# A change to a kernel

A Trainium2 kernel in Tile. Each change is traced through the code before it is run; then its result is given, and at the end why.

## The inputs

From the reference program:

~~~python
kernel_name = 'mk_hybrid_d1_jaxref_r8_02cb15'
~~~

The reference program's inputs, by name, type and shape:

~~~text
L0_attn_a_x: float32 [2, 1024, 256]
L0_attn_a_w_qkv: float32 [256, 288]
L0_attn_a_b_qkv: float32 [288]
L0_attn_a_w_fc: float32 [256, 256]
L0_attn_a_b_fc: float32 [256]
L0_attn_b_Wq: float32 [256, 256]
L0_attn_b_Wk: float32 [256, 256]
L0_attn_b_Wv: float32 [256, 256]
L0_attn_b_Wo: float32 [256, 256]
L0_ffn_w12: float32 [8, 256, 256]
L0_ffn_w3: float32 [8, 256, 128]
L0_ffn_router_w: float32 [8, 256]
L0_ffn_expert_bias: float32 [8]
L0_ffn_sw1: float32 [1024, 256]
L0_ffn_sw2: float32 [1024, 256]
L0_ffn_sw3: float32 [256, 1024]
~~~

## The kernel

This version passes the check below. Parts that the changes do not touch are left out, as marked.

~~~python
from collections import deque
from contextlib import ExitStack
from functools import partial
import numpy as np
import concourse.bass as bass
import concourse.tile as tile
from concourse import mybir
from concourse.masks import make_identity
from concourse._compat import with_exitstack
F32 = mybir.dt.float32
I32 = mybir.dt.int32
AF = mybir.ActivationFunctionType
ALU = mybir.AluOpType
AX = mybir.AxisListType
P = 128
BATCH, SEQ, E = 2, 1024, 256
H, D = 16, 16
NG = 4
TB = 512
# ... lines 20 to 26 stand in the diff
ENGINES = {
    mybir.EngineType.PE,
    mybir.EngineType.DVE,
    mybir.EngineType.Activation,
    mybir.EngineType.Pool,
    mybir.EngineType.SP,
}
SLOPES = [0.5 ** (h * 8.0 / H) for h in range(1, H + 1)]
@with_exitstack
def tile_block(ctx: ExitStack, tc: tile.TileContext, a: dict, out: bass.AP):
    nc = tc.nc
    const = ctx.enter_context(tc.tile_pool(name="const", bufs=1))
    lnp = ctx.enter_context(tc.tile_pool(name="ln", bufs=3))
    ap = ctx.enter_context(tc.tile_pool(name="attn", bufs=2))
    dp = ctx.enter_context(tc.tile_pool(name="attn_dr", bufs=2, space=bass.MemoryType.DRAM))
    fp = ctx.enter_context(tc.tile_pool(name="ffn", bufs=2))
    pool = ctx.enter_context(tc.tile_pool(name="psum", bufs=1, space=bass.MemoryType.PSUM))
    xs = []
    for tb in range(NTB):
        t = const.tile([P, TB // P, E], F32, tag=f"x{tb}", name=f"x{tb}")
        nc.sync.dma_start(t, a["x"][tb * TB : (tb + 1) * TB, :].rearrange("(t p) d -> p t d", p=P))
        xs.append(t)
# ... lines 49 to 54 left out
    def attention_weights(s, eng):
        w = {}
        for n in ("wk", "wv"):
            src = a[f"{s}_{n}"]
            w[n] = load(f"{s}_{n}", [P, src.shape[0] // P, src.shape[1]], rows(src), eng)
        w["bias"] = load(f"{s}_bias", list(a[f"{s}_bias"].shape), a[f"{s}_bias"], eng)
        return w
    def load_over(w, n, eng):
        src = a[f"{'ab'[w]}_{n}"]
        t = const.tile([P, src.shape[0] // P, src.shape[1]], F32, tag=n, name=f"{'ab'[w]}_{n}")
# ... lines 65 to 72 left out
    w_r = load("router", [P, EC, NX], rows(a["router"]), nc.gpsimd)
    e_bias = load("ebias", [P, NX], a["ebias"].partition_broadcast(P), nc.gpsimd)
# ... lines 75 to 78 left out
    hidden_keys = const.tile([P, TB], F32, tag="hidden", name="hidden")
    nc.gpsimd.memset(hidden_keys, 0.0)
    nc.gpsimd.affine_select(
        out=hidden_keys[:, TB - P : TB],
        in_=hidden_keys[:, TB - P : TB],
        compare_op=ALU.is_ge,
        fill=NEG,
# ... lines 86 to 89 left out
    later_keys = const.tile([P, P], F32, tag="later", name="later")
    nc.gpsimd.memset(later_keys, 0.0)
    nc.gpsimd.affine_select(
        out=later_keys,
        in_=later_keys,
        compare_op=ALU.is_ge,
        fill=NEG,
        base=0,
        pattern=[[1, P]],
        channel_multiplier=-1,
    )
    lower = const.tile([P, NX, NX], F32, tag="lower", name="lower")
    nc.gpsimd.memset(lower, 1.0)
    nc.gpsimd.affine_select(
        out=lower, in_=lower, compare_op=ALU.is_gt, fill=0.0, base=0, pattern=[[1, NX], [-1, NX]], channel_multiplier=0
    )
    before = const.tile([P, P], F32, tag="before", name="before")
    nc.gpsimd.memset(before, 1.0)
    nc.gpsimd.affine_select(
        out=before, in_=before, compare_op=ALU.is_gt, fill=0.0, base=0, pattern=[[1, P]], channel_multiplier=-1
# ... lines 110 to 115 stand in the diff
    nc.gpsimd.iota(row_at, pattern=[[0, 1]], base=0, channel_multiplier=1, allow_small_or_imprecise_dtypes=True)
    sorted_x = [dp.tile([NT * P, E], F32, tag=f"sx{i}", name=f"sx{i}", bufs=1) for i in range(2)]
    sorted_y = [dp.tile([NT * P, E], F32, tag=f"sy{i}", name=f"sy{i}", bufs=1) for i in range(2)]
    zeros = hidden_keys[:, 0:E]
    for t in sorted_x:
        nc.gpsimd.dma_start(t.rearrange("(j p) d -> p j d", p=P), zeros.unsqueeze(1).broadcast_to([P, NT, E]))
    nc.gpsimd.tensor_scalar(w_3, w_3, 0.5, None, ALU.mult)
    ps = [pool.tile([P, 2, 512], F32, tag=f"ps{i}", name=f"ps{i}") for i in range(4)]
    pairs, halves = deque(range(4)), []
    def one():
        if not halves:
            n, _ = two()
            halves.extend([(n, 0), (n, 1)])
        n, j = halves.pop(0)
        return (n, j), ps[n][:, j, :]
    def free_one(at):
        halves.insert(0, at)
        n = at[0]
        if (n, 0) in halves and (n, 1) in halves:
            halves.remove((n, 0))
            halves.remove((n, 1))
            pairs.append(n)
    turns_of = [0] * 4
    def two():
        n = pairs.popleft()
        turns_of[n] += 1
        return n, ps[n]
    def alone(at, ins):
        n, j = at
        own = ins.ins.engine
        key = f"bank{n}_{turns_of[n]}_"
        tc.add_to_no_dep_group(f"{key}{j}_{own}", ins.ins)
        for e in (mybir.EngineType.PE, mybir.EngineType.DVE, mybir.EngineType.Activation):
            if e != own:
                tc.declare_no_dep(ins.ins, group=f"{key}{1 - j}_{e}", reason="another bank of the pair")
    vector = deque()
    queue = deque()
    fill = deque()
    moves = deque()
    later = []
    def after(steps, f):
        later.append([steps, f])
    def chain(*steps):
        def add(i):
            if i < len(steps):
                q, f, *us = steps[i]
                f = partial(run, i, f)
                q.append((us[0], f) if us else f)
        def run(i, f):
            f()
            add(i + 1)
        add(0)
    def layernorm_pieces(s, tb, xh):
        x = xs[tb]
        nt = TB // P
        st = lnp.tile([P, nt, 6], F32, tag="st", name=f"st{s}_{tb}")
        mv = lnp.tile([P, nt, 2], F32, tag="mv", name=f"mv{s}_{tb}")
        rstd = lnp.tile([P, nt], F32, tag="rstd", name=f"rstd{s}_{tb}")
        def stats(t):
            nc.vector.bn_stats(st[:, t, :], x[:, t, :])
            nc.vector.bn_aggr(mv[:, t, :], st[:, t, :])
        ve = lnp.tile([P, nt], F32, tag="ve", name=f"ve{s}_{tb}")
        tmp = lnp.tile([P, nt], F32, tag="tmp", name=f"tmp{s}_{tb}")
        def guess():
            nc.vector.tensor_scalar(ve, mv[:, :, 1], 1e-5, None, ALU.add)
            nc.vector.tensor_scalar(rstd.bitcast(I32), ve.bitcast(I32), 1, None, ALU.arith_shift_right)
            nc.vector.tensor_scalar(
                rstd.bitcast(I32), rstd.bitcast(I32), -1.0, float(0x5F3759DF), ALU.mult, ALU.add
            )
        def newton():
            nc.vector.scalar_tensor_tensor(tmp, ve, -0.5, rstd, ALU.mult, ALU.mult)
            nc.vector.tensor_tensor(tmp, tmp, rstd, ALU.mult)
            nc.vector.scalar_tensor_tensor(rstd, tmp, 1.5, rstd, ALU.add, ALU.mult)
        def apply(t):
            h = lnp.tile([P, E], F32, tag=f"xh{s % 2}", name=f"xh{s}_{tb}_{t}", bufs=8 if s % 2 else 4)
# ... lines 191 to 193 left out
            xh.append(h)
        r = [(0.55, partial(stats, t)) for t in range(nt)] + [(0.5, guess)] + [(0.5, newton)] * 3
        return r + [(0.25, partial(apply, t)) for t in range(nt)]
    xts, xhs, turning = {}, {}, []
    def turn(s, tb, c, xh):
        if c == 0:
            xts[s, tb] = lnp.tile([P, EC, TB], F32, tag=f"xt{s % 2}", name=f"xt{s}_{tb}", bufs=1 + s % 2)
        xt = xts[s, tb]
        n, pt = one()
        for t in range(TB // P):
            alone(n, nc.tensor.transpose(pt[:, t * P : (t + 1) * P], xh[t][:, c * P : (c + 1) * P], ident))
        if c == 0:
            alone(n, nc.vector.tensor_copy(xt[:, c, :], pt))
        else:
            alone(n, nc.scalar.copy(xt[:, c, :], pt))
        free_one(n)
    def normalize(s, tb, then):
        xh = xhs[s, tb] = []
        def turns():
            todo = [partial(turn, s, tb, c, xh) for c in range(EC)] + [then]
            if s % 2:
                queue.extend(todo)
            else:
                turning.append(((s // 2, tb, 0), todo))
        vector.extend(layernorm_pieces(s, tb, xh) + [(0.0, turns)])
    LAG = 10
    units = [(w, tb, g4) for w in range(2) for tb in range(NTB) for g4 in range(NG)]
    qs, ks, vs, maxima = {}, {}, {}, {}
    def multi_query(w):
        return w == 0
    def key_tile(w, tb, g4):
        return ks[w, tb, 0 if multi_query(w) else g4]
    def queries(w, tb, g4):
        n, pq = one()
        for c in range(EC):
            alone(n, nc.tensor.matmul(
                pq,
                ws[w]["wq"][:, c, g4 * P : (g4 + 1) * P],
                xts[2 * w, tb][:, c, :],
                start=(c == 0),
                stop=(c == EC - 1),
            ))
        at = g4 if multi_query(w) else g4 * 2 + tb % 2
        q = ap.tile([P, TB], F32, tag="q", name=f"q{w}{tb}{g4}", bufs=5)
        qs[w, tb, g4] = q
        alone(n, nc.scalar.activation(q, pq, AF.Identity, bias=ws[w]["bias"][:, at : at + 1], scale=D**-0.5))
        free_one(n)
    def keys(w, tb, g4):
        n, pk = one()
        for c in range(EC):
            alone(n, nc.tensor.matmul(
# ... lines 245 to 250 left out
        k = ap.tile([P, TB], F32, tag="k", name=f"k{w}{tb}{g4}", bufs=8)
        ks[w, tb, g4] = k
        nb = ws[w]["bias"].shape[1]
        alone(n, nc.scalar.activation(k, pk, AF.Identity, bias=ws[w]["bias"][:, nb - 1 : nb]))
        free_one(n)
        if not multi_query(w):
            cols = slice(tb % 2 * TB, (tb % 2 + 1) * TB)
            for j, r in enumerate((R_LO, R_HI)):
                nc.gpsimd.dma_start(k[r:P:32, :], a["ramp"][j, cols].partition_broadcast(4))
    def values(w, tb, k0, vb, nh):
        nk = TB // P
        if k0 == 0:
            v = ap.tile([P, nk, nh, D + 1], F32, tag=f"v{w}", name=f"v{w}{tb}", bufs=3)
# ... lines 264 to 268 left out
        for i in range(vb):
            kt = k0 + i
            for c in range(EC):
                alone(n, nc.tensor.matmul(
# ... lines 273 to 278 left out
        if multi_query(w):
            alone(n, nc.vector.tensor_tensor(
                v[:, :, 0, 0:D], pv[:, :, 0, :], bv.unsqueeze(1).broadcast_to([P, nk, D]), ALU.add
            ))
        else:
            alone(n, nc.vector.tensor_copy(v[:, k0 : k0 + vb, :, 0:D], pv))
        free_one(n)
    def pieces(w, tb, g4):
        r = [partial(queries, w, tb, g4)]
        if not multi_query(w) or g4 == 0:
            r.append(partial(keys, w, tb, g4))
        if g4 == 0:
            nh = 1 if multi_query(w) else H
            vb = min(TB // P, TB // (nh * D))
            r += [partial(values, w, tb, k0, vb, nh) for k0 in range(0, TB // P, vb)]
# ... lines 294 to 300 left out
    def max_scores(n, t, ck, pr):
        w, tb, g4 = units[n]
        if t == ck == pr == 0:
            maxima[n] = (
                ap.tile([P, NG, TB // P], F32, tag="nm", name=f"nm{n}", bufs=3),
                ap.tile([P, NG, TB // P], F32, tag="mx", name=f"mx{n}", bufs=3),
            )
        wd = (t + 1) * P if ck == tb % 2 else TB
        return heads(pr, qs[w, tb, g4], t * P, key_tile(w, tb - tb % 2 + ck, g4), 0, wd)
    def max_read(n, t, ck, pr, ns, pair):
        w, tb, g4 = units[n]
        nm, mx = maxima[n]
        if ck == tb % 2:
            wd = (t + 1) * P
            for j in range(2):
                h = 2 * pr + j
                junk = ap.tile([P, TB], F32, tag="junk", name=f"junk{n}_{t}_{h}", bufs=1)
                nc.vector.tensor_tensor_reduce(
                    junk[:, 0:wd],
                    pair[:, j, 0:wd],
                    hidden_keys[:, TB - wd : TB],
                    -1.0,
                    -NEG,
                    ALU.add,
                    ALU.min,
                    nm[:, h, t : t + 1],
                )
# ... lines 328 to 336 stand in the diff
        row = ap.tile([NG * 4, P], F32, tag="row", name=f"row{n}", bufs=1)
        alone(bank, nc.scalar.copy(row, pm))
        free_one(bank)
        nc.sync.dma_start(qs[w, tb, g4][R_SHIFT:P:32, :].rearrange("p (t i) -> p t i", i=P), row)
    def first_query(n, kb):
        return max(0, kb - 4 * (units[n][1] % 2)) * P
    def exp_scores(n, kb, pr):
        w, tb, g4 = units[n]
        k = key_tile(w, tb - tb % 2 + kb // 4, g4)
        return heads(pr, k, kb % 4 * P, qs[w, tb, g4], first_query(n, kb), TB)
    def exp_read(n, kb, pr, ns, pair, e):
        w, tb, g4 = units[n]
        c0 = first_query(n, kb)
        diagonal = kb >= 4 * (tb % 2)
        for j in range(2):
            if diagonal and not multi_query(w) and SLOPES[g4 * 4 + 2 * pr + j] * P > 80:
                blk = pair[:, j, c0 : c0 + P]
                nc.vector.tensor_tensor(blk, blk, later_keys, ALU.add)
        nc.scalar.activation(e[:, 2 * pr : 2 * pr + 2, c0:TB], pair[:, :, c0:TB], AF.Exp)
        pairs.append(ns)
        if diagonal:
            blk = e[:, 2 * pr : 2 * pr + 2, c0 : c0 + P]
            nc.gpsimd.affine_select(
# ... lines 360 to 362 left out
                fill=0.0,
# ... lines 364 to 368 left out
    def weigh(n, k0, es):
        w, tb, g4 = units[n]
        v = vs[w, tb - tb % 2 + k0 // 4]
        bank, av = one()
        for i, e in enumerate(es):
            c0 = first_query(n, k0 + i)
            for g in range(4):
                alone(bank, nc.tensor.matmul(
                    av[g * 32 : g * 32 + D + 1, c0:TB],
                    v[:, i, 0 if multi_query(w) else g4 * 4 + g, :],
                    e[:, g, c0:TB],
# ... lines 380 to 382 left out
        if k0 == 0:
            u = ap.tile([P, TB], F32, tag="u", name=f"u{n}", bufs=2)
            alone(bank, nc.scalar.copy(u, av))
            parts[n] = u
        else:
            u = parts[n]
            alone(bank, nc.vector.tensor_tensor(u, u, av, ALU.add))
        free_one(bank)
        if k0 == 4 * (tb % 2):
            gather(n, parts.pop(n))
    outs, done = {}, {}
    def gather(n, u):
        w, tb, g4 = units[n]
        if g4 % 2 == 0:
            outs[w, tb] = (
                ap.tile([P, TB], F32, tag="uc", name=f"uc{n}", bufs=3),
                ap.tile([P, TB], F32, tag="rb", name=f"rb{n}", bufs=2),
            )
        uc, rb = outs[w, tb]
        den = ap.tile([P, 16], F32, tag="den", name=f"den{n}", bufs=2)
# ... lines 403 to 407 left out
        after(2, partial(divide, n, den, uc, rb))
    def divide(n, den, uc, rb):
        w, tb, g4 = units[n]
        nc.vector.reciprocal(den, den)
        row = dp.tile([4, TB], F32, tag="dr", name=f"dr{n}", bufs=2)
# ... lines 413 to 416 left out
        if g4 % 2 == 1:
            after(2, partial(multiply, n, uc, rb))
    def multiply(n, uc, rb):
        w, tb, g4 = units[n]
        nc.gpsimd.tensor_tensor(uc, uc, rb, ALU.mult)
        done.setdefault((w, tb), []).append(uc)
        if g4 == NG - 1:
            for t in range(0, TB // P, 2):
                queue.append(partial(project, w, tb, t))
            queue.append(partial(start_ffn, w, tb))
            if (w, tb) == (0, NTB - 1):
                queue.append(partial(load_over, 1, "wo", nc.sync))
    def project(w, tb, t0):
        n, po = one()
        po = po.rearrange("p (k d) -> p k d", k=2)
        for k in range(2):
            for g in range(2):
                alone(n, nc.tensor.matmul(
                    po[:, k, :],
                    done[w, tb][g][:, (t0 + k) * P : (t0 + k + 1) * P],
                    ws[w]["wo"][:, g, :],
                    start=(g == 0),
                    stop=(g == 1),
                ))
# ... lines 441 to 456 stand in the diff
        def small(x, shape):
            return fp.tile(shape, F32, tag=x, name=f"{x}{n}", bufs=1)
        sg, sel, rank, top = (small(x, [P, nt, NX]) for x in ("sg", "sel", "rank", "top"))
        tot = small("tot", [P, nt])
        full = [P, nt, NX, NX]
        gt, eq = small("gt", full), small("eq", full)
        other = sel.unsqueeze(2).broadcast_to(full)
        own = sel.unsqueeze(3).broadcast_to(full)
        def scores():
            bank, pr = one()
            pr = pr[:, 0 : nt * NX].rearrange("p (t e) -> p t e", e=NX)
            for t in range(nt):
                for c in range(EC):
                    mm = nc.tensor.matmul(
                        pr[:, t, :], xt[:, c, t * P : (t + 1) * P], w_r[:, c, :], start=(c == 0), stop=(c == EC - 1)
                    )
                    alone(bank, mm)
            alone(bank, nc.scalar.activation(sg, pr, AF.Tanh, scale=0.5))
            free_one(bank)
        def selection():
            nc.vector.tensor_scalar(sg, sg, 0.5, 0.5, ALU.mult, ALU.add)
            nc.vector.tensor_tensor(sel, sg, e_bias.unsqueeze(1).broadcast_to([P, nt, NX]), ALU.add)
# ... lines 479 to 482 left out
        def equal_before():
            nc.vector.tensor_tensor(eq, eq, lower.unsqueeze(1).broadcast_to(full), ALU.mult)
        def ranks():
            nc.vector.tensor_tensor(gt, gt, eq, ALU.add)
            nc.vector.tensor_reduce(rank, gt, AX.X, ALU.add)
        def best():
            nc.vector.tensor_scalar(m0, rank, 0.5, None, ALU.is_lt)
            nc.vector.tensor_scalar(m1, rank, 1.0, None, ALU.is_equal)
            nc.vector.scalar_tensor_tensor(top, rank, 1.5, sg, ALU.is_lt, ALU.mult)
        def shares():
            nc.vector.tensor_reduce(tot, top, AX.X, ALU.add)
            nc.vector.tensor_scalar(tot, tot, 1e-9, None, ALU.add)
            nc.vector.reciprocal(tot, tot)
            nc.vector.scalar_tensor_tensor(
                cw, top, 0.5, tot.unsqueeze(2).broadcast_to([P, nt, NX]), ALU.mult, ALU.mult
            )
        def chosen():
            then()
            vector.append((0.7, shares))
        v = [(selection, 0.35), (better, 0.45), (equal, 0.45), (equal_before, 0.45), (ranks, 0.9), (best, 0.55)]
        chain((queue, scores), *[(vector, x, us) for x, us in v], (vector, chosen, 0.0))
    counts = [const.tile([P, 2 - i, 4 + SEQ // P, NX], F32, tag=f"counts{i}", name=f"counts{i}") for i in range(2)]
# ... lines 505 to 511 stand in the diff
        both, at = small("both", [P, nt, NX]), small("at", [P, nt, NX])
        tiles, first, end = (small(x, [P, NX]) for x in ("tiles", "first", "end"))
        tiles_i = end.bitcast(I32)
        part = small("part", [P, NX, NX])
        mine = small("gt", [P, 2, nt, NX])
        row = small("row", [P, 2, nt])
        past, expert = small("eq", [P, NT, NX]), small("expert", [P, NT])
        pos = fp.tile([P, 2, nt], I32, tag="pos", name=f"pos{f}", bufs=2)
        share = fp.tile([P, 2, nt], F32, tag="share", name=f"share{f}", bufs=2)
        wrow = fp.tile([P, NT], I32, tag="wrow", name=f"wrow{f}", bufs=2)
        placed[f] = pos, share, wrow
        a0, a1 = counts
        def either():
            nc.vector.tensor_tensor(both, picked[:, 0, :, :], picked[:, 1, :, :], ALU.add)
        def counting():
            bank, pc = one()
            pc = pc[:, 0 : 2 * nt * NX]
            for k, lhs in enumerate((ones, before)):
                mm = nc.tensor.matmul(
                    pc[:, k * nt * NX : (k + 1) * nt * NX],
                    lhs,
                    both.rearrange("p t e -> p (t e)"),
                    start=True,
# ... lines 535 to 552 stand in the diff
            nc.vector.scalar_tensor_tensor(
                at, first.unsqueeze(1).broadcast_to([P, nt, NX]), float(P), at, ALU.mult, ALU.add
            )
        def pick(what, to):
            nc.vector.tensor_tensor(mine, picked, what.unsqueeze(1).broadcast_to([P, 2, nt, NX]), ALU.mult)
            nc.vector.tensor_reduce(to, mine, AX.X, ALU.add)
# ... lines 559 to 570 stand in the diff
        def weights():
# ... lines 572 to 578 stand in the diff
    def by_row(ap):
# ... lines 580 to 592 stand in the diff
    def load_block(i):
        if i < len(blocks):
            w = fp.tile([P, EC, 2 * P], F32, tag="w12", name=f"w{i}", bufs=3)
            nc.sync.dma_start(w, a["w12"][i % NS])
            loaded[i] = w
    hs = {}
    def gate(i):
        ln, tb, c = blocks[i]
        load_block(i + 2)
        bank, pg = one()
        for k in range(EC):
            mm = nc.tensor.matmul(pg, loaded[i][:, k, 0:P], xts[ln, tb][:, k, :], start=(k == 0), stop=(k == EC - 1))
            alone(bank, mm)
        h = fp.tile([P, TB], F32, tag="h", name=f"h{i}", bufs=5)
        alone(bank, nc.scalar.activation(h, pg, AF.Tanh, scale=0.5))
        alone(bank, nc.vector.scalar_tensor_tensor(h, h, 1.0, pg, ALU.add, ALU.mult))
        free_one(bank)
        hs[i] = h
    def linear(i):
        ln, tb, c = blocks[i]
        w = loaded.pop(i)
        bank, pl = one()
        for k in range(EC):
            mm = nc.tensor.matmul(pl, w[:, k, P : 2 * P], xts[ln, tb][:, k, :], start=(k == 0), stop=(k == EC - 1))
            alone(bank, mm)
        alone(bank, nc.vector.tensor_tensor(hs[i], hs[i], pl, ALU.mult))
        free_one(bank)
    def shared_out(i0, t0):
        ln, tb, c0 = blocks[i0]
        bank, po = one()
        po = po.rearrange("p (k d) -> p k d", k=2)
        for k in range(2):
            cols = slice((t0 + k) * P, (t0 + k + 1) * P)
            for i in range(4):
                alone(bank, nc.tensor.matmul(po[:, k, :], hs[i0 + i][:, cols], w_3[:, c0 + i, :], start=(i == 0), stop=(i == 3)))
        x = xs[tb][:, t0 : t0 + 2, :]
# ... lines 629 to 644 stand in the diff
            nc.sync.dma_start(
                xr[:, 0:n, :], sorted_x[f % 2][j0 : j0 + n * P, :].rearrange("(k p) d -> p k d", p=P)
# ... lines 647 to 656 stand in the diff
            for c in range(EC):
                alone(bank, nc.tensor.transpose(pt[:, c, k, :], xr[:, k, c * P : (c + 1) * P], ident))
        xt = fp.tile([P, EC, 2, P], F32, tag="xst", name=f"xst{f}_{g}", bufs=2)
        alone(bank, nc.vector.tensor_copy(xt[:, :, 0:n, :], pt[:, :, 0:n, :]))
        free_one(bank)
# ... lines 662 to 671 stand in the diff
                    cols = slice(c * E + j * P, c * E + (j + 1) * P)
                    mm = nc.tensor.matmul(
                        gu[:, j, k, :], w[:, cols], xt[:, c, k, :], start=(c == 0), stop=(c == EC - 1)
                    )
                    alone(bank, mm)
        h = fp.tile([P, 2, P], F32, tag="ht", name=f"ht{f}_{g}", bufs=2)
        alone(bank, nc.scalar.activation(h[:, 0:n, :], gu[:, 0, 0:n, :], AF.Tanh, scale=0.5))
        alone(
            bank,
            nc.vector.scalar_tensor_tensor(h[:, 0:n, :], h[:, 0:n, :], 1.0, gu[:, 0, 0:n, :], ALU.add, ALU.mult),
        )
        alone(bank, nc.vector.tensor_tensor(h[:, 0:n, :], h[:, 0:n, :], gu[:, 1, 0:n, :], ALU.mult))
        free_one(bank)
# ... lines 685 to 694 stand in the diff
        alone(bank, nc.scalar.copy(y[:, 0:n, :], py[:, 0:n, :]))
        free_one(bank)
        j0 = 2 * g * P
        nc.sync.dma_start(
            sorted_y[f % 2][j0 : j0 + n * P, :].rearrange("(k p) d -> p k d", p=P), y[:, 0:n, :]
        )
    def collect(f, t):
        pos = placed[f][0]
        for k in range(2):
            y = fp.tile([P, E], F32, tag="yg", name=f"yg{f}_{t}_{k}", bufs=4)
            nc.gpsimd.indirect_dma_start(y, None, sorted_y[f % 2], by_row(pos[:, k, t : t + 1]))
# ... lines 706 to 717 stand in the diff
        if done_parts[ln, tb] == 2:
            if ln == 1:
                normalize(2, tb, partial(ready.add, (1, tb)))
# ... lines 721 to 732 stand in the diff
    def next_ffn():
# ... lines 734 to 740 stand in the diff
        i0 = ((ln // 2) * NTB + tb) * NS
        r, late = [], []
        for c in range(c0, c0 + 4):
            r += [(1.7, partial(gate, i0 + c)), (1.7, partial(linear, i0 + c))]
        return r, [(3.4, partial(shared_out, i0 + c0, t)) for t in range(0, TB // P, 2)]
    def shared_end(ln, tb):
# ... lines 747 to 765 stand in the diff
    rest = {}
    def begin_routed(f):
        for g in range(2):
            fetch_weights(f, g)
# ... lines 770 to 794 stand in the diff
    max_steps, exp_steps = [], []
    for n, (w, tb, g4) in enumerate(units):
        max_steps += [(n, t, ck) for t in range(TB // P) for ck in range(tb % 2 + 1)]
        exp_steps += [(n, kb) for kb in range(4 * (tb % 2) + 4)]
    def prepare(n):
        queue.extend(pieces(*units[n]))
# ... lines 801 to 808 stand in the diff
        load_block(1)
        normalize(0, 0, partial(added_bias, 0))
        while vector:
            vector.popleft()[1]()
        asked, normed = 0, 1
        ending, es = None, []
        im = ix = i = 0
        credit = spare = 0.0
        total = len(max_steps)
        while ix < total or later or queue or vector or fill or waiting or moves:
            m = x = None
            if im < total and max_steps[im][0] in prepared:
                m = max_steps[im]
                im += 1
            lag = im - ix > LAG or im == total or not m
# ... lines 824 to 829 stand in the diff
            for half in range(2):
                if x:
# ... lines 832 to 875 stand in the diff
            for y in later:
                y[0] -= 1
            i += 1
        assert not es and len(pairs) == 4
def _heads_cols(w):
    r = np.zeros((w.shape[0], H, 32), np.float32)
    r[:, :, :D] = w.reshape(w.shape[0], H, D)
    return r.reshape(w.shape[0], H * 32)
def _arrays(i):
    i = {k: np.asarray(v) for k, v in i.items()}
    a = {}
    a["x"] = i["L0_attn_a_x"].reshape(BATCH * SEQ, E)
    w, bias = i["L0_attn_a_w_qkv"], i["L0_attn_a_b_qkv"]
    a["a_wq"] = _heads_cols(w[:, :E])
    wk = np.zeros((E, 4, 32), np.float32)
# ... lines 891 to 900 left out
    key = one.copy()
# ... lines 902 to 912 left out
    pos = np.arange(SEQ)
    a["ramp"] = np.stack([pos - TB // 2, pos - TB - TB // 2]).astype(np.float32)
# ... lines 915 to 921 left out
    w = gated(i["L0_ffn_w12"][:, :HR], i["L0_ffn_w12"][:, HR:]).reshape(NX, P, 2 * E)
    a["w_e"] = np.concatenate([w, i["L0_ffn_w3"].transpose(0, 2, 1)], 2).reshape(NX * P, 3 * E)
    return {k: np.ascontiguousarray(v) for k, v in a.items()}
def kernel(**inputs):
    import concourse.bacc as bacc
    from concourse.bass_utils import run_bass_kernel_spmd
# ... lines 928 to 932 left out
    out = nc.dram_tensor("out_0_dram", (BATCH * SEQ, E), F32, kind="ExternalOutput").ap()
# ... lines 934 to 936 left out
    return r.results[0]["out_0_dram"].reshape(BATCH, SEQ, E)
~~~

## The check

Each version is built for the chip and then run in the instruction-level simulator with its race detector on. The run must end, and the outputs must be finite and agree with the reference within bounds. A version can fail by a data race, a semaphore race, a deadlock, NaN or inf, wrong values, a read of memory that it has not written, or a refusal by the build. The simulator fills memory that was never written with NaN and refuses most reads of bytes that still belong to an earlier tile. Tile gives a tile its slot at its first write; tiles of one tag take their slots in the order in which the code first writes them, while other ready work may be reordered; a deadlock over slots is found when the kernel is built.

## Change 1, to the kernel above

~~~diff
--- before.py
+++ after.py
@@ -20,7 +20,8 @@
 NTB = BATCH * SEQ // TB
 NX, HS, HR = 8, 1024, 128
 NS = HS // 128
-NT = 2 * SEQ // 128 + NX - 1
+SORTED = [(1, (0,)), (1, (1,)), (1, (2, 3)), (3, (0, 1)), (3, (2,)), (3, (3,))]
+TILES = [2 * len(tbs) * TB // 128 + NX - 1 for _, tbs in SORTED]
 EC = E // P
 NEG = -1e30
 R_SHIFT, R_LO, R_HI = 16, 17, 18
@@ -110,6 +111,7 @@
     )
     ones = const.tile([P, P], F32, tag="ones", name="ones")
     nc.gpsimd.memset(ones, 1.0)
+    NT = max(TILES)
     tile_at = const.tile([P, NT], F32, tag="tile_at", name="tile_at")
     nc.gpsimd.iota(tile_at, pattern=[[1, NT]], base=0, channel_multiplier=0, allow_small_or_imprecise_dtypes=True)
     row_at = const.tile([P, 1], F32, tag="row_at", name="row_at")
@@ -328,9 +330,13 @@
         else:
             nc.vector.tensor_reduce(mx[:, 2 * pr : 2 * pr + 2, t], pair, AX.X, ALU.max, negate=True)
         pairs.append(ns)
-    def max_end(n):
+    def max_join(n):
+        nm, mx = maxima[n]
+        if units[n][1] % 2 == 1:
+            nc.vector.tensor_tensor(nm, nm, mx, ALU.min)
+    def max_turn(n):
         w, tb, g4 = units[n]
-        nm, mx = maxima.pop(n)
+        nm, _ = maxima.pop(n)
         bank, pm = one()
         pm = pm[0 : NG * 4, 0:P]
         alone(bank, nc.tensor.transpose(pm, nm.rearrange("p h t -> p (h t)"), ident))
@@ -441,16 +447,22 @@
         x = xs[tb][:, t0 : t0 + 2, :]
         alone(n, nc.vector.tensor_tensor(x, x, po, ALU.add))
         free_one(n)
-    picks, placed, scattered = {}, {}, set()
+    picks, placed, scattered, collected = {}, {}, set(), set()
+    def sorting(ln, tb):
+        return next(f for f, (l, tbs) in enumerate(SORTED) if l == ln and tb in tbs)
+    def token_tile(f, t):
+        return SORTED[f][1][t * P // TB], t % (TB // P)
     def routing(ln, tb, then):
         xt = xts[ln, tb]
         nt = TB // P
         n = f"{ln}_{tb}"
-        f, t0 = (ln // 2) * BATCH + tb // 2, tb % 2 * nt
+        f = sorting(ln, tb)
+        tbs = SORTED[f][1]
+        t0 = tbs.index(tb) * nt
         if t0 == 0:
             picks[f] = (
-                fp.tile([P, 2, 2 * nt, NX], F32, tag="picked", name=f"picked{f}", bufs=1),
-                fp.tile([P, 2 * nt, NX], F32, tag="cw", name=f"cw{f}", bufs=1),
+                fp.tile([P, 2, len(tbs) * nt, NX], F32, tag="picked", name=f"picked{f}", bufs=1),
+                fp.tile([P, len(tbs) * nt, NX], F32, tag="cw", name=f"cw{f}", bufs=1),
             )
         m0, m1 = (picks[f][0][:, k, t0 : t0 + nt, :] for k in range(2))
         cw = picks[f][1][:, t0 : t0 + nt, :]
@@ -505,7 +517,7 @@
     for t in counts:
         nc.gpsimd.memset(t, 0.0)
     def places(f):
-        nt = SEQ // P
+        nt, NT = len(SORTED[f][1]) * TB // P, TILES[f]
         picked, cw = picks.pop(f)
         def small(x, shape):
             return fp.tile(shape, F32, tag=x, name=f"{x}{f}", bufs=1)
@@ -535,18 +547,18 @@
                     stop=True,
                 )
                 alone(bank, mm)
-            alone(bank, nc.scalar.copy(a0[:, :, 4:, :], pc.rearrange("p (k t e) -> p k t e", k=2, e=NX)))
+            alone(bank, nc.scalar.copy(a0[:, :, 4 : 4 + nt, :], pc.rearrange("p (k t e) -> p k t e", k=2, e=NX)))
             free_one(bank)
         def along():
             x, y = a0[:, 0, :, :], a1[:, 0, :, :]
-            nc.vector.tensor_tensor(y[:, 4:, :], x[:, 4:, :], x[:, 3:-1, :], ALU.add)
-            nc.vector.tensor_tensor(x[:, 4:, :], y[:, 4:, :], y[:, 2:-2, :], ALU.add)
-            nc.vector.tensor_tensor(y[:, 4:, :], x[:, 4:, :], x[:, 0:-4, :], ALU.add)
+            for d in (1, 2, 4):
+                nc.vector.tensor_tensor(y[:, 4 : 4 + nt, :], x[:, 4 : 4 + nt, :], x[:, 4 - d : 4 - d + nt, :], ALU.add)
+                x, y = y, x
         def tiling():
             nc.vector.tensor_scalar(tiles_i, a1[:, 0, 3 + nt, :], float(P - 1), None, ALU.add)
             nc.vector.tensor_scalar(tiles_i, tiles_i, 7, None, ALU.arith_shift_right)
             nc.vector.tensor_copy(tiles, tiles_i)
-            nc.vector.tensor_tensor(at, a1[:, 0, 3 : 3 + nt, :], a0[:, 1, 4:, :], ALU.add)
+            nc.vector.tensor_tensor(at, a1[:, 0, 3 : 3 + nt, :], a0[:, 1, 4 : 4 + nt, :], ALU.add)
         def starts():
             nc.vector.tensor_tensor(part, lower, tiles.unsqueeze(1).broadcast_to([P, NX, NX]), ALU.mult)
             nc.vector.tensor_reduce(first, part, AX.X, ALU.add)
@@ -559,12 +571,12 @@
         def rows_known():
             nc.vector.tensor_copy(pos, row)
             for t in range(nt):
-                moves.append(partial(scatter, f, t))
+                moves.append((2, partial(scatter, f, t)))
         def passed():
             nc.vector.tensor_tensor(end, first, tiles, ALU.add)
             nc.vector.tensor_tensor(
                 past,
-                tile_at.unsqueeze(2).broadcast_to([P, NT, NX]),
+                tile_at[:, 0:NT].unsqueeze(2).broadcast_to([P, NT, NX]),
                 end.unsqueeze(1).broadcast_to([P, NT, NX]),
                 ALU.is_ge,
             )
@@ -572,7 +584,7 @@
             nc.vector.tensor_reduce(expert, past, AX.X, ALU.add)
             nc.vector.tensor_scalar(expert, expert, float(NX - 1), float(P), ALU.min, ALU.mult)
             nc.vector.tensor_scalar(wrow, expert, row_at[:, 0:1], None, ALU.add)
-            moves.append(partial(begin_routed, f))
+            moves.append((4, partial(begin_routed, f)))
         v = [(along, 0.65), (tiling, 0.7), (starts, 0.65), (partial(pick, at, row), 0.6), (rows_known, 0.2)]
         v += [(passed, 0.55), (weights, 0.6), (partial(pick, cw, share), 0.6)]
         chain((vector, either, 0.2), (queue, counting), *[(vector, x, us) for x, us in v])
@@ -580,13 +592,14 @@
         return bass.IndirectOffsetOnAxis(ap, 0)
     def scatter(f, t):
         pos = placed[f][0]
-        h = xhs[(f // BATCH) * 2 + 1, f % BATCH * 2 + t // 4][t % 4]
+        tb, i = token_tile(f, t)
+        h = xhs[SORTED[f][0], tb][i]
         for k in range(2):
             d = nc.gpsimd.indirect_dma_start(sorted_x[f % 2], by_row(pos[:, k, t : t + 1]), h, None)
             tc.declare_no_dep(d.ins, group=f"scatter{f}", reason="rows of one writer each")
             tc.add_to_no_dep_group(f"scatter{f}", d.ins)
             nc.gpsimd.nop()
-        if t == SEQ // P - 1:
+        if t == len(SORTED[f][1]) * TB // P - 1:
             scattered.add(f)
     blocks = [(ln, tb, c) for ln in (1, 3) for tb in range(NTB) for c in range(NS)]
     loaded = {}
@@ -629,16 +642,16 @@
         alone(bank, nc.vector.tensor_tensor(x, x, po, ALU.add))
         free_one(bank)
     turned, tile_w, tile_h = {}, {}, {}
-    def group(g):
-        return range(2 * g, min(2 * g + 2, NT))
+    def group(f, g):
+        return range(2 * g, min(2 * g + 2, TILES[f]))
     def fetch_weights(f, g):
         wrow = placed[f][2]
-        for j in group(g):
+        for j in group(f, g):
             w = fp.tile([P, 3 * E], F32, tag="wt", name=f"wt{f}_{j}", bufs=4)
             nc.gpsimd.indirect_dma_start(w, None, a["w_e"], by_row(wrow[:, j : j + 1]))
             tile_w[f, j] = w
     def fetch_tokens(f, g):
-        n = len(group(g))
+        n = len(group(f, g))
         if n:
             xr = fp.tile([P, 2, E], F32, tag="xr", name=f"xr{f}_{g}", bufs=2)
             j0 = 2 * g * P
@@ -647,10 +660,10 @@
             )
             turned[f, g] = xr
     def turn_tiles(f, g):
-        if 2 * g >= NT:
+        if 2 * g >= TILES[f]:
             return
         xr = turned[f, g]
-        n = len(group(g))
+        n = len(group(f, g))
         bank, pt = one()
         pt = pt.rearrange("p (c k i) -> p c k i", c=EC, k=2)
         for k in range(n):
@@ -662,10 +675,10 @@
         turned[f, g] = xt
     def hidden_tiles(f, g):
         xt = turned.pop((f, g))
-        n = len(group(g))
+        n = len(group(f, g))
         bank, gu = one()
         gu = gu.rearrange("p (j k i) -> p j k i", j=2, k=2)
-        for k, i in enumerate(group(g)):
+        for k, i in enumerate(group(f, g)):
             w = tile_w[f, i]
             for j in range(2):
                 for c in range(EC):
@@ -685,10 +698,10 @@
         tile_h[f, g] = h
     def out_tiles(f, g):
         h = tile_h.pop((f, g))
-        n = len(group(g))
+        n = len(group(f, g))
         bank, py = one()
         py = py.rearrange("p (k d) -> p k d", k=2)
-        for k, i in enumerate(group(g)):
+        for k, i in enumerate(group(f, g)):
             w = tile_w.pop((f, i))
             alone(bank, nc.tensor.matmul(py[:, k, :], h[:, k, :], w[:, 2 * E : 3 * E], start=True, stop=True))
         y = fp.tile([P, 2, E], F32, tag="yt", name=f"yt{f}_{g}", bufs=2)
@@ -706,12 +719,12 @@
             back[f, t, k] = y
     def combine(f, t):
         share = placed[f][1]
-        tb = f % BATCH * 2 + t // 4
-        x = xs[tb][:, t % 4, :]
+        tb, i = token_tile(f, t)
+        x = xs[tb][:, i, :]
         for k in range(2):
             nc.vector.scalar_tensor_tensor(x, back.pop((f, t, k)), share[:, k, t : t + 1], x, ALU.mult, ALU.add)
-        if t % 4 == 3:
-            part_done((f // BATCH) * 2 + 1, tb)
+        if i == TB // P - 1:
+            part_done(SORTED[f][0], tb)
     back, done_parts = {}, {}
     def part_done(ln, tb):
         done_parts[ln, tb] = done_parts.get((ln, tb), 0) + 1
@@ -721,12 +734,13 @@
             else:
                 nc.sync.dma_start(out[tb * TB : (tb + 1) * TB, :].rearrange("(t p) d -> p t d", p=P), xs[tb])
     def collect_all(f):
-        nt = SEQ // P
+        nt = len(SORTED[f][1]) * TB // P
         for t in range(nt):
-            moves.append(partial(collect, f, t))
+            moves.append((2, partial(collect, f, t)))
             if t:
-                moves.append(partial(combine, f, t - 1))
-        moves.append(partial(combine, f, nt - 1))
+                moves.append((0, partial(combine, f, t - 1)))
+        moves.append((0, partial(combine, f, nt - 1)))
+        moves.append((0, partial(collected.add, f)))
     ready, waiting, shared_done = set(), [], set()
     def start_ffn(w, tb):
         waiting.append((2 * w + 1, tb))
@@ -734,7 +748,8 @@
         if waiting:
             ln, tb = waiting[0]
             n = (ln // 2) * NTB + tb
-            if n < 2 or (n - 2 in shared_done and n // 2 - 1 in scattered and not rest):
+            f = sorting(ln, tb)
+            if not rest and (n < 2 or n - 2 in shared_done) and (f < 2 or f - 2 in collected):
                 waiting.pop(0)
                 normalize(ln, tb, partial(ffn, ln, tb))
     def shared_pieces(ln, tb, c0):
@@ -747,19 +762,16 @@
         shared_done.add((ln // 2) * NTB + tb)
         part_done(ln, tb)
     def ffn(ln, tb):
-        f = (ln // 2) * BATCH + tb // 2
-        if tb % 2 == 0:
-            routing(ln, tb, lambda: None)
-        else:
-            routing(ln, tb, partial(places, f))
+        f = sorting(ln, tb)
+        last = tb == SORTED[f][1][-1]
+        routing(ln, tb, partial(places, f) if last else lambda: None)
         h0, y0 = shared_pieces(ln, tb, 0)
         h1, y1 = shared_pieces(ln, tb, 4)
         y1.append((0.0, partial(shared_end, ln, tb)))
-        if tb % 2 == 0:
+        if f < len(SORTED) - 1:
             fill.extend(h0 + h1[:2] + y0 + h1[2:] + y1)
-        elif f < 2 * BATCH - 1:
-            fill.extend(h0 + h1[:2] + y0 + h1[2:] + y1)
-            rest[f] = deque()
+            if last:
+                rest[f] = deque()
         else:
             fill.extend(h0 + h1[:2] + y0)
             rest[f] = deque(h1[2:] + y1)
@@ -770,25 +782,22 @@
             fetch_tokens(f, g)
         after(3, partial(routed, f, rest.pop(f)))
     def routed(f, between):
-        def hide(g):
-            turn_tiles(f, g + 1)
-            fetch_tokens(f, g + 2)
-            hidden_tiles(f, g)
-        def both(g):
-            if g:
-                put(g - 1)
-            hide(g)
-        def put(g):
-            out_tiles(f, g)
-            fetch_weights(f, g + 2)
+        ng = (TILES[f] + 1) // 2
+        def step(g):
+            if g > 0:
+                out_tiles(f, g - 1)
+                fetch_weights(f, g + 1)
+            if g < ng:
+                turn_tiles(f, g + 1)
+                fetch_tokens(f, g + 2)
+                hidden_tiles(f, g)
         fill.append((0.5, partial(turn_tiles, f, 0)))
-        for g in range((NT + 1) // 2):
-            fill.append((3.0, partial(both, g)))
+        for g in range(ng + 1):
+            fill.append((3.0 if g < ng else 0.9, partial(step, g)))
             if between:
                 fill.append(between.popleft())
-        fill.append((0.9, partial(put, (NT + 1) // 2 - 1)))
         fill.extend(between)
-        fill.append((0.0, partial(after, 2, partial(collect_all, f))))
+        fill.append((0.0, partial(after, 1, partial(collect_all, f))))
     def added_bias(tb):
         nc.gpsimd.tensor_tensor(xs[tb], xs[tb], bo.unsqueeze(1).broadcast_to([P, TB // P, E]), ALU.add)
         ready.add((0, tb))
@@ -801,8 +810,9 @@
         if units[n] == (0, NTB - 1, NG - 1):
             queue.append(partial(load_over, 1, "wq", nc.sync))
         queue.append(partial(prepared.add, n))
-    RATE = 1.6
-    VECTOR = 0.8
+    RATE, SPREAD = 1.7, 20
+    VECTOR = 0.6
+    MOVES = 3
     prepared, ended = set(), {}
     with tc.manual_schedule(engines=ENGINES):
         load_block(0)
@@ -824,6 +834,7 @@
             if ix < im and lag and ended.get(exp_steps[ix][0], i) <= i - 2:
                 x = exp_steps[ix]
                 ix += 1
+            import builtins as _b; _c='B' if m and x else 'M' if m else 'X' if x else '-'; _b.print('~'+(_c if fill else _c.lower().replace('-','_')), flush=True)
             got = [(max_scores(*m, half) if m else None, exp_scores(*x, 1 - half) if x else None) for half in range(2)]
             if x:
                 es.append(ap.tile([P, 4, TB], F32, tag="e", name=f"e{ix}", bufs=4))
@@ -832,44 +843,47 @@
                     exp_read(*x, 1 - half, *got[half][1], es[-1])
                 if m:
                     max_read(*m, half, *got[half][0])
-            if m and units[m[0]][1] % 2 and (im == total or max_steps[im][0] != m[0]):
-                nc.vector.tensor_tensor(*maxima[m[0]][:1], *maxima[m[0]], ALU.min)
+            unit_ends = m and (im == total or max_steps[im][0] != m[0])
+            if unit_ends:
+                max_join(m[0])
+            cur = max_steps[im - 1][0] if im else -1
+            busy = 1 if m or x else 4
             for half in range(2):
                 if turning and asked < len(units) and turning[0][0] == units[asked]:
                     queue.extend(turning.pop(0)[1])
-                cur = max_steps[im - 1][0] if im else -1
                 if asked < len(units) and asked <= cur + 1 and units[asked][:2] in ready:
                     prepare(asked)
                     asked += 1
                 if normed < NTB and cur >= 0 and units[cur][:2] == (0, normed - 1):
                     normalize(0, normed, partial(added_bias, normed))
                     normed += 1
-                for _ in range(1 if m or x else 4):
-                    spare = min(spare + VECTOR, 2 * VECTOR)
-                    while vector and spare > 0:
-                        us, f = vector.popleft()
-                        f()
-                        spare -= us
+                spare = min(spare + busy * VECTOR, 2 * busy * VECTOR)
+                while vector and spare > 0:
+                    us, f = vector.popleft()
+                    f()
+                    spare -= us
+                for _ in range(busy):
                     if queue:
                         queue.popleft()()
-                for _ in range(2 if m or x else 8):
-                    if moves:
-                        moves.popleft()()
-                credit = min(credit + RATE, 2 * RATE)
-                while fill and credit > 0:
-                    cost, f = fill.popleft()
-                    f()
-                    credit -= cost
-                if half == 1 and ending is not None:
-                    max_end(ending)
-                    ended[ending] = i
-                    ending = None
                 next_ffn()
+            room = busy * MOVES
+            while moves and room > 0:
+                n, f = moves.popleft()
+                f()
+                room -= n
+            rate = min(max(sum(us for us, _ in fill) / SPREAD, RATE), 2 * RATE)
+            credit = min(credit + rate, 2 * rate)
+            while fill and credit > 0:
+                us, f = fill.popleft()
+                f()
+                credit -= us
+            if ending is not None:
+                max_turn(ending)
+                ended[ending] = i
+            ending = m[0] if unit_ends else None
             if x and x[1] % 4 == 3:
                 weigh(x[0], x[1] - 3, es)
                 es = []
-            if m and (im == total or max_steps[im][0] != m[0]):
-                ending = m[0]
             for y in [y for y in later if y[0] <= 0]:
                 later.remove(y)
                 y[1]()
~~~

### Trace

1. The diff in order.
 - `SORTED`/`TILES` replace global `NT`. Local `NT = max(TILES)` sizes `tile_at`, `sorted_x` and `sorted_y`.
 - `max_end` becomes `max_turn` (PE transpose, one bank), and `max_join` takes the DVE min into `nm` out of the main loop.
 - `routing` and `places` take shapes from `SORTED[f]`: tags `picked`, `cw`, `pos`, `share`, `wrow`, and the `counts` slices.
 - `along` becomes a loop over d; `moves` entries become (cost, f).
 - `scatter` and `combine` use `token_tile`, `collect_all` takes its `nt` from `SORTED[f]`; `collected` is new.
 - The `next_ffn` gate is rewritten.
 - `group(f, g)` is bounded by `TILES[f]`; `routed` is rewritten as `step`.
 - Rates change, a Python print appears, and the main loop pays `fill` once per trip.

2. Tile counts. One `tb` gives 2*512/128 + 7 = 15 tiles; two give 2*1024/128 + 7 = 23, the old constant. `TILES` is [15, 15, 23, 23, 15, 15]. Local `NT` is 23 and is assigned before `tile_at` and the DRAM tiles. `places` binds its own `NT`, so `past`, `expert` and `wrow` have that width and `tile_at[:, 0:NT]` matches. With 1024 pairs over 8 experts, at most 15 tiles hold rows. No row leaves the 23-tile DRAM buffers.

3. Does `along` still end in `a1`? With d=1, `a1[4:4+nt]` = a0 + a0 shifted by one. After the swap, d=2 writes a0 from a1. After the second swap, d=4 writes a1 from a0. Columns 0..3 stay at the zeros of the `memset`; the lowest index at d=4 is 0. `tiling` reads `a1[:, 0, 3 + nt, :]`: column 7 for nt=4, column 11 for nt=8, both just written. `a0[:, 1, 4 : 4 + nt]` keeps the matmul's prefix counts, since `along` touches index 0 only. A short sorting after a long one leaves stale columns above 4+nt, which nothing reads. The numbers are right.

4. `max_join` runs right after the unit's last `max_read`, and `max_turn` pops `maxima` one trip later. `mx` is read only for odd `tb`, where `max_read` fills it. `ending` is set after its test, so the transpose comes one trip late; `ended` gates the first exp at `i - 2`. `maxima` has bufs=3 with few units open. This holds.

5. Last group. For 15 tiles ng = 8 and `group(f, 7)` is range(14, 15), so n = 1. `step(7)` calls `turn_tiles(f, 8)`, which returns because 16 >= 15; `fetch_tokens(f, 9)` has n = 0. `step(8)` runs `out_tiles(f, 7)` and fetches an empty range. For 23 tiles ng = 12 and group 11 is tile 22 alone. Every `turned`, `tile_h` and `tile_w` key is made before its pop.

6. `token_tile(2, 5)` gives tb = `SORTED[2][1][1]` = 3 and index 1; `picks[2]` is created at t0 = 0 when tb = 2. For f = 4, tb = 2 is alone with t0 = 0. `combine` calls `part_done` at index 3 of each tb. The mapping is consistent.

7. Can `xh1` (8 bufs, two tbs) block? (1,3) overwrites tb 1's slots, so scatter(1) must be coded earlier. The gate has no `scattered`, but 1 in `shared_done` means `ffn(1,1)` ran and set `rest[1]`. An empty `rest` means `begin_routed(1)` popped it, and `moves` holds it behind the scatters. Closed. (3,0) reuses tb 2's slots, needing scatter(2), while `rest[2]` is set only at `ffn(1,3)`. A gap exists between popping (1,3) and that call. Both tbs arrive with attention ends: cumulative exp steps 96 for (1,3), 112 for (3,0). The normalize of about 5.2 at 1.2 per trip fits in the 16 trips between.

8. DRAM reuse: `sorted_x[f % 2]` is rewritten by sorting f+2, whose start needs f in `collected`, added after the last combine is coded. The group `scatter{f}` drops dependencies only between scatters of one f, which hit distinct rows. Tokens of f are read by `nc.sync` through a tracked tile. No unordered pair appears.

9. Weight slots: `wt` has bufs=4, and `begin_routed` fetches groups 0 and 1, four tiles for an even start. If `begin_routed(f+1)` is coded before the last `fetch_weights` of f, the four slots would go to f+1 while f still needs one, and the instructions would wait on each other. The new gate does not name this; only pacing separates them. Earlier, sortings were two tbs apart. Now f=0/1, 3/4 and 4/5 are closer.

10. Pacing by hand. A tb's shared pieces cost 16*1.7 + 4*3.4 = 40.8; a routed 15-tile run costs about 25, a 23-tile one about 37. `fill` is paid 1.7 to 3.4 per trip. f=0: `begin_routed(0)` near trip 50, run finished near 75; (1,1) arrives near 64 and `begin_routed(1)` near 84. This is clear.

11. f=3 to 4: (3,1) arrives near 160, `ffn` near 168, routed near 183. (3,2) is held by `rest[3]` to about 180, giving `begin_routed(4)` near 199. The last fetch of f=3 falls near 197, with the added pieces lifting the rate to 3.4. The margin is a few trips, as an estimate.

12. f=4 to 5: routed(4) enters `fill` near 202 with about 31 ahead of it. Attention ends near 202, (3,3) arrives near 208, and idle trips run vector and moves four times faster while `fill` is not. `begin_routed(5)` could come near 216 to 218, with the last fetch of f=4 about then. Exact trips are not counted here. Neither outcome is proved; the estimate's error exceeds the margin.

13. The new `print` is host Python and emits no instruction. Bank accounting keeps `one`/`free_one` pairs. New operands are slices of known tiles on the same engines.

14. Forecast: arithmetic, shapes and reuse of the DRAM buffers close. The riskiest new access is the `wt` fetch of the next sorting, separated by `fill` pacing; `f - 2 in collected` and `not rest` close the other buffers. A cycle over `wt` slots in the tail is the main way to fail; passing is somewhat likelier.

Verdict before the run: it passes the check (chance of passing: 62 in 100).

### Result

The version deadlocked.

~~~text
DeadlockException: Deadlock detected!
Tile wt3_22_8873 (needed by I-8876, InstDMACopy from kernel.py::651) is waiting for a slot of tag 'wt' of pool 'ffn' (bufs=4); all of that tag's slots are held by wt4_0_8848, wt4_1_8852, wt4_2_8858, wt4_3_8862.
If the tiles on a line above must be live at the same time, raise bufs= for their tag or give some of them another tag.
  line 948, in kernel: with tile.TileContext(nc) as tc:
~~~

## Trying a fix

Step 9 named this fault. The message's `wt3_22` is the only tile of group 11, fetched in `step(10)`; `wt4_0` to `wt4_3` are the four fetches of `begin_routed(4)`, coded before it, and take all four `wt` slots. The start needs an explicit gate.

~~~diff
--- before.py
+++ after.py
@@ -750,5 +750,7 @@
             n = (ln // 2) * NTB + tb
             f = sorting(ln, tb)
-            if not rest and (n < 2 or n - 2 in shared_done) and (f < 2 or f - 2 in collected):
+            old = sorting(2 * ((n - 2) // NTB) + 1, (n - 2) % NTB) if n > 1 else None
+            free = n < 2 or (n - 2 in shared_done and old in scattered)
+            if not rest and free and (f < 2 or f - 2 in collected):
                 waiting.pop(0)
                 normalize(ln, tb, partial(ffn, ln, tb))
@@ -776,6 +778,9 @@
             fill.extend(h0 + h1[:2] + y0)
             rest[f] = deque(h1[2:] + y1)
-    rest = {}
+    rest, emptied = {}, set()
     def begin_routed(f):
+        if f > 0 and f - 1 not in emptied:
+            after(1, partial(begin_routed, f))
+            return
         for g in range(2):
             fetch_weights(f, g)
@@ -792,4 +797,6 @@
                 fetch_tokens(f, g + 2)
                 hidden_tiles(f, g)
+            else:
+                emptied.add(f)
         fill.append((0.5, partial(turn_tiles, f, 0)))
         for g in range(ng + 1):
~~~

Every `out_tiles` of a sorting is now coded before the next sorting's first `wt` and `xr` fetches, for 3 to 4 and 4 to 5 alike. The deferred call keeps `later` non-empty while `fill` drains, so the loop cannot stop early. The `scattered` test closes the `xh1` gap of step 7. Moved pacing could still expose another slot or Pool queue cycle in the tail, but no such order is visible in the printed lines. Chance of passing: 77 in 100.

The patched version passed the check.

The run confirms that the build now orders all instructions and that the outputs agree; the patched version was not run on a chip. The gate on `emptied` cures the fault and keeps the change's six sortings. It gives up writing a sorting's first `wt` and `xr` fetches among the last pieces of the routed run before it, and it waits for the last `out_tiles`, two steps after the last `fetch_weights` that has tiles to fetch. The `scattered` test for `xh1` rode along; no run tested it alone, so it is not proven.

## Why change 1 failed

By the check's rule, tiles of one tag are first written in code order, so the tag's slots go to the next sorting when its fetches are written first. The readers of those tiles are written after `hidden_tiles(3, 11)`, which needs the tile that was left without a slot; under `manual_schedule` neither side can move. Before the change only pacing protected these lines, with two token blocks in every sorting.

On a chip. The build stops while the instructions are being ordered, so no program exists and nothing reaches a chip.

The trace in hindsight. Step 9 named the cycle and said that "only pacing separates them". Step 11 then compared `begin_routed(4)` "near 199" with a last fetch "near 197" and let this pair go, with a margin of "a few trips". The message shows the opposite order: `wt4_0` to `wt4_3` were written before `wt3_22`. By its own numbers the margin was two trips, on estimates of the kind whose error, by step 12, exceeds the margin. Step 12 moved the worry to 4 and 5, while the build failed at 3 and 4, and step 14 still leaned to a pass.

Step 14 was also wrong that `f - 2 in collected` and `not rest` close the other buffers: tag `xr` has two slots, `begin_routed` fills both through `fetch_tokens`, and no printed condition of the failing version keeps that behind the previous sorting's last `fetch_tokens`. In the patched version the `emptied` gate does.

The printed code showed the danger without trip counts: sorting 3 spans two blocks and needs 12 groups, sorting 4 spans one block, and no condition mentions the end of `routed(3)`.

Step 7's `xh1` argument also ends on pacing: `rest` is set only in `ffn`, well after `waiting.pop(0)`. The patched version asks for `old in scattered` there.

To carry over. When rounds of work share a tag's slots and a change alters their sizes or their order, look for a condition that keeps the next round from taking every slot while the previous round still has a tile of that tag to write, if the next round's readers are written behind the readers of that tile. If only pacing estimates separate them and the margin is within their error, count the order as unprotected.
